# A change to a kernel

A Trainium2 kernel in raw Bass. Each change is traced through the code before it is run; then its result is given, and at the end why.

## The inputs

The reference program's inputs, by name, type and shape:

~~~text
x: float32 [16, 64, 512]
ctx_4096: float32 [16, 64, 512]
mask_BxSxS2_ff0: float32 [16, 64, 64]
g_xattn: float32 [2]
g_ffn: float32 [2]
L0_xattn_Wq: float32 [64, 64]
L0_xattn_bq: float32 [64]
L0_xattn_Wk: float32 [64, 64]
L0_xattn_bk: float32 [64]
L0_xattn_Wv: float32 [64, 64]
L0_xattn_bv: float32 [64]
L0_xattn_Wo: float32 [64, 64]
L0_xattn_bo: float32 [64]
L0_ffn_W_base: float32 [512, 512]
L0_ffn_b_base: float32 [512]
L0_ffn_W_router: float32 [8, 512]
L0_ffn_lora_A: float32 [8, 16, 512]
L0_ffn_lora_B: float32 [8, 512, 16]
L1_xattn_wq: float32 [512, 4096]
L1_xattn_wk: float32 [512, 1024]
L1_xattn_wv: float32 [512, 1024]
L1_xattn_wo: float32 [4096, 512]
L1_ffn_gate_qweight: int32 [64, 1376]
L1_ffn_gate_scales: float32 [4, 1376]
L1_ffn_gate_qzeros: int32 [4, 172]
L1_ffn_gate_g_idx: int32 [512]
L1_ffn_up_qweight: int32 [64, 1376]
L1_ffn_up_scales: float32 [4, 1376]
L1_ffn_up_qzeros: int32 [4, 172]
L1_ffn_up_g_idx: int32 [512]
L1_ffn_down_qweight: int32 [172, 512]
L1_ffn_down_scales: float32 [10, 512]
L1_ffn_down_qzeros: int32 [10, 64]
L1_ffn_down_g_idx: int32 [1376]
~~~

## The kernel

This version passes the check below. Parts that the changes do not touch are left out, as marked.

~~~python
from contextlib import ExitStack
import numpy as np
import concourse.bass as bass
from concourse import mybir
F32 = mybir.dt.float32
F32R = mybir.dt.float32r
I32 = mybir.dt.int32
U32 = mybir.dt.uint32
BF16 = mybir.dt.bfloat16
ALU = mybir.AluOpType
ACT = mybir.ActivationFunctionType
AX = mybir.AxisListType
P = 128
B, C, D = 16, 64, 512
TOK = B * C
NT = TOK // P
BT = P // C
DC = D // P
HALF = 512
NHALF = TOK // HALF
TPH = HALF // P
EPS = 1e-5
LH, LHD, WIN = 8, 8, 16
# ... lines 24 to 31 stand in the diff
GRP = NQ // NKV
PIECES = 6
INTER, PACK, BITS = 1376, 8, 4
NTI = -(-INTER // P)
GK, GD = D // 128, INTER // 128
MATS = (("gate", D, INTER, GK), ("up", D, INTER, GK), ("down", INTER, D, GD))
# ... lines 38 to 48 left out
def build_program(nc, a, out):
    with ExitStack() as top:
        def sbuf(ctx, name, shape, dt=F32):
            return ctx.enter_context(nc.sbuf_tensor(name, shape, dt))
        ps = top.enter_context(nc.psum_tensor("ps", [P, 8, 512], F32))
        x = sbuf(top, "x", [P, NT, D])
        ident = sbuf(top, "ident", [P, P])
        gate = sbuf(top, "gate", [P, 4])
# ... lines 57 to 61 left out
        g = dict(ps=ps, x=x, ident=ident, gate=gate, stats=stats, mv=mv, veps=veps, rstd=rstd, mhalf=mhalf)
# ... lines 63 to 111 left out
def piece_number(pair, odd, piece):
    return PIECES * (2 * pair + odd) + piece
# ... lines 114 to 120 left out
def piece_view(g, odd, piece, part):
    if piece in (WK, WV):
        return g["wkv" + part][:, 0 if piece == WK else 1, :, :]
    if piece in (Q01, Q23):
        half = 0 if piece == Q01 else 1
        return g["wq" + part][:, :, half * 2 * DK:(half + 1) * 2 * DK]
    half = piece - O01
    return g["wo" + part][:, odd, 2 * half:2 * half + 2, :]
def load_piece(sp, a, g, pair, odd, piece, first=False):
    if not first:
        sp.wait_ge(g["low_ready"], piece_number(pair, odd, piece) - 1)
    dst = stage_view(g, piece)
    landed = g["piece_landed"][piece % 2]
    kv, w = 2 * pair + odd, 2 * DK
    if piece in (WK, WV):
        src = a["wk" if piece == WK else "wv"].rearrange("(c p) n -> p c n", p=P)[:, :, bass.ds(kv * DK, DK)]
    elif piece in (Q01, Q23):
# ... lines 138 to 140 left out
    sp.dma_start(dst, src).then_inc(landed, 16)
def landed_count(pair, odd, piece):
    return 16 * (PIECES // 2 * (2 * pair + odd) + piece // 2 + 1)
def high_piece(act, g, pair, odd, piece):
    act.wait_ge(g["piece_landed"][piece % 2], landed_count(pair, odd, piece))
    act.activation(piece_view(g, odd, piece, "h"), stage_view(g, piece), ACT.Copy).then_inc(g["high_ready"], 1)
def low_piece(pool, g, pair, odd, piece):
    pool.wait_ge(g["high_ready"], piece_number(pair, odd, piece) + 1)
    pool.tensor_tensor(piece_view(g, odd, piece, "l"), stage_view(g, piece),
                       piece_view(g, odd, piece, "h").bitcast(F32), ALU.subtract).then_inc(g["low_ready"], 1)
def windowed_attention(nc, a, g):
    ps, x, ident, gate = g["ps"], g["x"], g["ident"], g["gate"]
    stats, mv, veps, rstd, mhalf = g["stats"], g["mv"], g["veps"], g["rstd"], g["mhalf"]
    with ExitStack() as ctx:
        def sb(name, shape, dt=F32):
            return ctx.enter_context(nc.sbuf_tensor(name, shape, dt))
        def sem(name):
            return ctx.enter_context(nc.semaphore(name))
        ctxt = sb("ctxt", [P, NT, D])
        w4 = sb("w4", [P, 4, P])
        bias = sb("bias", [P, 4])
# ... lines 162 to 171 stand in the diff
        sc = sb("sc", [P, 2, D])
        mx = sb("mx", [P, D // P, BH])
# ... lines 174 to 184 stand in the diff
        small_landed = sem("small_landed")
        tables_landed = sem("tables_landed")
        half_set = sem("half_set")
        pad_zeroed = sem("pad_zeroed")
        gate_ready = sem("gate_ready")
        spread_ready = sem("spread_ready")
        dve_step = sem("dve_step")
# ... lines 192 to 199 stand in the diff
        sc_ready = sem("sc_ready")
        fwd_done = sem("fwd_done")
# ... lines 202 to 232 stand in the diff
            xr = a["x"].rearrange("b s d -> (b s) d")
            cr = a["ctx"].rearrange("b s d -> (b s) d")
            sp.dma_start(x[:, 0, :], xr[0:P, :]).then_inc(x_landed[0], 16)
            sp.dma_start(w4[:, :, :], a["W4"].rearrange("p (j c) -> p j c", j=4)).then_inc(w4_landed, 16)
            sp.dma_start(ctxt[:, 0, :], cr[0:P, :]).then_inc(ctx_landed[0], 16)
            for i in range(1, NT):
                sp.dma_start(x[:, i, :], xr[i * P:(i + 1) * P, :]).then_inc(x_landed[i], 16)
                sp.dma_start(ctxt[:, i, :], cr[i * P:(i + 1) * P, :]).then_inc(ctx_landed[i], 16)
# ... lines 241 to 248 left out
        def _(pool):
            pool.memset(kpad[:, :, :], 0.0).then_inc(pad_zeroed, 1)
            pool.memset(vpad[:, :, :], 0.0).then_inc(pad_zeroed, 1)
            pool.memset(mhalf[:, :], -0.5).then_inc(half_set, 1)
            pool.memset(g["srow"], 0.0).then_inc(g["cleared"], 1)
            for zq in g["zq"]:
                pool.memset(zq, 0).then_inc(g["cleared"], 1)
            pool.wait_ge(half_set, 1)
# ... lines 257 to 282 stand in the diff
        def _(act):
            act.dma_start(bias[:, :], a["bias"]).then_inc(small_landed, 16)
# ... lines 285 to 337 stand in the diff
                if 0 <= m < 3:
                    scales_scalar(act, g, m, k)
        @block.vector
        def _(dve):
            chain = [0]
            def link(ins):
                chain[0] += 1
                ins.then_inc(dve_step, 1)
                dve.wait_ge(dve_step, chain[0])
            def statistics(i):
                dve.wait_ge(x_landed[i], 16)
                link(dve.bn_stats(stats[:, i, :], x[:, i, :]))
                link(dve.bn_aggr(mv[:, i, :], stats[:, i, :]))
                dve.tensor_scalar(veps[:, i:i + 1], mv[:, i, 1:2], EPS, None, ALU.add).then_inc(var_ready, 1)
# ... lines 352 to 382 stand in the diff
                    link(dve.reciprocal(rs[:, :, :], sm[:, :, :]))
                    dve.tensor_tensor(att[:, :, :, :], att[:, :, :, :],
# ... lines 385 to 405 stand in the diff
                if s + 2 < NT:
                    normalise(s + 2)
            row_variances(dve, g, st)
# ... lines 409 to 495 stand in the diff
def stat_sems(sem):
    return {n: sem(f"next_{n}") for n in ("sums_done", "aggr_done", "var_ready", "rstd_ready")}
def row_sums(dve, g, st, i):
    dve.bn_stats(g["stats"][:, i, :], g["x"][:, i, :]).then_inc(st["sums_done"], 1)
def row_variances(dve, g, st):
    dve.wait_ge(st["sums_done"], NT)
    for i in range(NT):
        last = dve.bn_aggr(g["mv"][:, i, :], g["stats"][:, i, :])
    last.then_inc(st["aggr_done"], 1)
    dve.wait_ge(st["aggr_done"], 1)
    dve.tensor_scalar(g["veps"][:, :], g["mv"][:, :, 1], EPS, None, ALU.add).then_inc(st["var_ready"], 1)
def row_scales(pool, g, st):
    pool.wait_ge(st["var_ready"], 1)
    pool.tensor_tensor(g["rstd"][:, :], g["veps"][:, :], g["mhalf"][:, :], ALU.pow).then_inc(st["rstd_ready"], 1)
def norm_rows(dve, g, n, xn, i):
    if i >= 2:
        dve.wait_ge(n["xt_done"], i - 1)
    dve.tensor_scalar(xn[:, i % 2, :], g["x"][:, i, :], g["mv"][:, i, 0:1], g["rstd"][:, i:i + 1],
                      ALU.subtract, ALU.mult).then_inc(n["xn_ready"], 1)
def norm_turn(pe, g, n, xn, banks, i):
    pe.wait_ge(n["xn_ready"], i + 1)
    if i >= len(banks):
        pe.wait_ge(n["xl_ready"], i - len(banks) + 1)
    for c in range(DC):
        last = pe.transpose(g["ps"][:, banks[i % len(banks)], c * P:(c + 1) * P], xn[:, i % 2, c * P:(c + 1) * P], g["ident"][:, :])
    last.then_inc(n["xt_done"], 1)
def norm_high(act, g, n, banks, i):
    act.wait_ge(n["xt_done"], i + 1)
    act.activation(g["xh"][:, :, i * P:(i + 1) * P], g["ps"][:, banks[i % len(banks)], :].rearrange("p (c t) -> p c t", c=DC),
                   ACT.Copy).then_inc(n["xh_ready"], 1)
def norm_low(dve, g, n, banks, i):
    dve.wait_ge(n["xh_ready"], i + 1)
    t = slice(i * P, (i + 1) * P)
    dve.tensor_tensor(g["xl"][:, :, t], g["ps"][:, banks[i % len(banks)], :].rearrange("p (c t) -> p c t", c=DC),
                      g["xh"][:, :, t].bitcast(F32), ALU.subtract).then_inc(n["xl_ready"], 1)
def norm_vector(dve, g, n, xn, banks):
    norm_rows(dve, g, n, xn, 0)
    norm_rows(dve, g, n, xn, 1)
    for i in range(2, NT):
        norm_rows(dve, g, n, xn, i)
# ... lines 536 to 541 left out
def norm_tensor(pe, g, n, xn, banks):
    for i in range(NT):
        norm_turn(pe, g, n, xn, banks, i)
def three_passes(pe, dst, lhs, rhs, chunks, first=True, final=True):
    for c in range(chunks):
        (lh, ll), (rh, rl) = lhs(c), rhs(c)
        pe.matmul(dst, lh, rh, start=(first and c == 0), stop=False)
        pe.matmul(dst, lh, rl, start=False, stop=False)
        last = pe.matmul(dst, ll, rh, start=False, stop=(final and c == chunks - 1))
# ... lines 551 to 571 left out
def scales_scalar(act, g, m, k):
    ncols = MATS[m][2]
    rows, rest, cols = g["rows"], g["rest"], slice(COL0[m], COL0[m] + ncols)
    if k == 0:
        act.wait_ge(g["scales_landed"], 48 * (m + 1))
        act.activation(rows[0:96, cols], g["srow"][0:96, 0:ncols], ACT.Copy).then_inc(g["scales_step"], 1)
    elif k == 1:
        act.wait_ge(g["rest_ready"], 2 * m + 1)
        act.activation(rows[32:64, cols], rest[32:64, 0:ncols], ACT.Copy).then_inc(g["scales_step"], 1)
        act.activation(rows[64:96, cols], rest[64:96, 0:ncols], ACT.Copy).then_inc(g["scales_step"], 1)
    else:
        act.wait_ge(g["rest_ready"], 2 * m + 2)
        act.activation(rows[64:96, cols], rest[64:96, 0:ncols], ACT.Copy).then_inc(g["parts_ready"], 1)
def scales_pool(pool, g, m, k):
    ncols = MATS[m][2]
    cols = slice(COL0[m], COL0[m] + ncols)
    before = (g["srow"] if k == 0 else g["rest"])[0:96, 0:ncols]
    pool.wait_ge(g["scales_step"], 3 * m + (1 if k == 0 else 3))
    pool.tensor_tensor(g["rest"][0:96, 0:ncols], before, g["rows"][0:96, cols], ALU.subtract).then_inc(g["rest_ready"], 1)
# ... lines 591 to 601 left out
def routed_lora(nc, a, g):
    ps, x, ident, gate = g["ps"], g["x"], g["ident"], g["gate"]
    ER = NE * RANK
    with ExitStack() as ctx:
        def sb(name, shape, dt=F32):
            return ctx.enter_context(nc.sbuf_tensor(name, shape, dt))
        def sem(name):
            return ctx.enter_context(nc.semaphore("b_" + name))
        xn = sb("b_xn", [P, 2, D])
# ... lines 611 to 631 left out
        ch, cl = g["ch"], g["cl"]
# ... lines 633 to 638 left out
        xb_ready = sem("xb_ready")
        step = sem("step")
        n = norm_sems(sem, "n")
        st = stat_sems(sem)
# ... lines 643 to 654 left out
        out_done = sem("out_done")
        x_ready = sem("x_ready")
# ... lines 657 to 674 left out
        def _(pool):
            pool.wait_ge(g["lora_landed"], 16 * LORA_LOADS)
            pool.wait_ge(wh_ready, 1)
            pool.tensor_tensor(lal[:, :, :], la_raw[:, :, :], lah[:, :, :].bitcast(F32), ALU.subtract).then_inc(wl_ready, 1)
            pool.wait_ge(wh_ready, 2)
            pool.tensor_tensor(wbl[:, :, :], wb_raw[:, :, :], wbh[:, :, :].bitcast(F32), ALU.subtract).then_inc(wl_ready, 1)
            pool.wait_ge(gb_ready, 1)
            for i in range(NT):
                pool.wait_ge(n["xn_ready"], i + 1)
                pool.tensor_tensor(x[:, i, :], x[:, i, :], gb[:, :], ALU.add).then_inc(xb_ready, 1)
            for u in range(DC * NHALF):
# ... lines 686 to 688 left out
                pool.tensor_tensor(cl[:, c, t], c_raw[:, u % 2, :], ch[:, c, t].bitcast(F32), ALU.subtract).then_inc(cl_ready, 1)
# ... lines 690 to 693 left out
        def _(act):
            act.wait_ge(g["lora_landed"], 16 * LORA_LOADS)
            act.activation(lah[:, :, :], la_raw[:, :, :], ACT.Copy).then_inc(wh_ready, 1)
            norm_scalar(act, g, n, XT)
            act.activation(wbh[:, :, :], wb_raw[:, :, :], ACT.Copy).then_inc(wh_ready, 1)
            act.activation(gb[:, :], bb[:, :], ACT.Copy, scale=gate[:, 2:3]).then_inc(gb_ready, 1)
            for h in range(NHALF):
                act.wait_ge(small_done, h + 1)
                act.activation(lgT[:, h * HALF:(h + 1) * HALF], ps[0:NE, SMALL[h], :], ACT.Copy).then_inc(small_ready, 1)
            for h in range(NHALF):
                act.wait_ge(small_done, NHALF + h + 1)
                act.activation(hT[:, h * HALF:(h + 1) * HALF], ps[:, SMALL[h], :], ACT.Copy).then_inc(small_ready, 1)
            act.wait_ge(diff_ready, 1)
            act.activation(e2[:, :], dl[:, :], ACT.Exp).then_inc(e2_ready, 1)
            for u in range(DC * NHALF):
                c, h = u % DC, u // DC
                act.wait_ge(c_landed[u % 2], 16 * (u // 2 + 1))
                act.activation(ch[:, c, h * HALF:(h + 1) * HALF], c_raw[:, u % 2, :], ACT.Copy).then_inc(ch_ready, 1)
# ... lines 712 to 714 left out
        def _(dve):
# ... lines 716 to 757 left out
            dve.tensor_tensor(dl[:, :], top8[:, :, 1], top8[:, :, 0], ALU.subtract).then_inc(diff_ready, 1)
# ... lines 759 to 778 left out
            for i in range(NT + 1):
                if i + 1 < NT:
                    widen(i + 1)
                if i < NT:
                    dve.wait_ge(wxT_done, i + 1)
                    if i >= 2:
                        dve.wait_ge(out_done, i - 1)
                    dve.tensor_tensor(hwT[:, i % 2, :], ps[:, WX, 0:P], hT[:, i * P:(i + 1) * P], ALU.mult)\
                       .then_inc(hw_ready, 1)
                if i >= 1:
                    j = i - 1
                    dve.wait_ge(out_done, i)
                    dve.wait_ge(xb_ready, i)
                    dve.scalar_tensor_tensor(x[:, j, :], ps[:, OUT[j % 4], :], gate[:, 2:3], x[:, j, :], ALU.mult, ALU.add)\
                       .then_inc(x_ready, 1)
                    dve.wait_ge(x_ready, i)
# ... lines 795 to 799 left out
        def _(pe):
# ... lines 801 to 819 left out
            def base(i):
                t = slice(i * P, (i + 1) * P)
                if i >= 4:
                    pe.wait_ge(x_ready, i - 3)
                three_passes(pe, ps[:, OUT[i % 4], :], lambda c: (g["xh"][:, c, t], g["xl"][:, c, t]),
                             lambda c: (wbh[:, c, :], wbl[:, c, :]), DC, final=False)
            def experts(i):
# ... lines 827 to 829 left out
                pe.transpose(ps[:, WX, 0:P], wx[:, i % 2, :], ident[:, :]).then_inc(wxT_done, 1)
# ... lines 831 to 833 left out
                pe.matmul(ps[:, OUT[i % 4], :], hwT[:, i % 2, :], lb[:, :], start=False, stop=True).then_inc(out_done, 1)
# ... lines 835 to 839 left out
def rotary_attention(nc, a, g):
    ps, x, ident, gate = g["ps"], g["x"], g["ident"], g["gate"]
# ... lines 842 to 847 left out
    KEYS = GROUPS * C
# ... lines 849 to 853 left out
    BANK_OF = (0, 1, 0, 1, 0)
# ... lines 855 to 866 left out
    with ExitStack() as ctx:
        def sb(name, shape, dt=F32):
            return ctx.enter_context(nc.sbuf_tensor(name, shape, dt))
        def sem(name):
            return ctx.enter_context(nc.semaphore("c_" + name))
        ch, cl = g["ch"], g["cl"]
# ... lines 873 to 878 left out
        xn = sb("c_xn", [P, 2, D])
# ... lines 880 to 888 left out
        st = stat_sems(sem)
# ... lines 890 to 910 left out
        x_ready = sem("x_ready")
        PROJ = (0, 1)
        SC, TR, PV, WO = 2, 3, (4, 5), (6, 7)
# ... lines 914 to 971 left out
        def _(act):
# ... lines 973 to 998 left out
            def exps(b, c):
                act.wait_ge(min_ready, step_number(b, c) + 1)
                for u in range(GROUPS):
                    part = s[:, c % 2, u * C:(u + 1) * C]
                    act.activation(part, part, ACT.Exp, scale=-1.0, bias=mn[:, c % 2, u:u + 1],
                                   accum_out=sm[:, c % 2, u:u + 1]).then_inc(exp_ready, 1)
            def turned(b, c):
# ... lines 1006 to 1046 left out
        def _(dve):
# ... lines 1048 to 1095 left out
            def add(b, c, last):
# ... lines 1097 to 1148 left out
        def _(pe):
            def project(b, sl, p):
                h = sl % NHALF
                count = NROT * (SLOTS2 * b + sl)
                t = slice(h * HALF, (h + 1) * HALF)
                dst = ps[:, PROJ[BANK_OF[p]], :]
                if p == 0 and sl >= 1:
                    pe.wait_ge(rope_a, count)
                elif p == 1 and sl >= 1:
                    pe.wait_ge(vl_ready, SLOTS2 * b + sl)
                elif p >= 2:
                    pe.wait_ge(rope_a, count + p - 1)
                pieces = PIECES * (2 * b + sl // NHALF)
                if p == 0:
                    pe.wait_ge(low_ready, pieces + WK + 1)
                    last = three_passes(pe, dst, lambda k: (wkvh[:, 0, k, :], wkvl[:, 0, k, :]),
                                        lambda k: (ch[:, k, t], cl[:, k, t]), DC)
                else:
                    pe.wait_ge(low_ready, pieces + (Q01 if p <= 2 else Q23) + 1)
                    cols = slice((p - 1) * DK, p * DK)
                    last = three_passes(pe, dst, lambda k: (wqh[:, k, cols], wql[:, k, cols]),
                                        lambda k: (g["xh"][:, k, t], g["xl"][:, k, t]), DC)
                last.then_inc(proj_done, 1)
            def project_v(b, sl):
# ... lines 1173 to 1177 left out
                three_passes(pe, ps[:, value_banks(b, sl)[0], :], lambda k: (wkvh[:, 1, k, :], wkvl[:, 1, k, :]),
                             lambda k: (ch[:, k, t], cl[:, k, t]), DC).then_inc(vproj_done, 1)
# ... lines 1180 to 1184 left out
            def scores(b, c):
# ... lines 1186 to 1190 left out
                dst = ps[:, SC, 0:KEYS]
# ... lines 1192 to 1198 left out
            def turn(b, c):
# ... lines 1200 to 1203 left out
                dst = ps[:, TR, 0:KEYS]
# ... lines 1205 to 1221 left out
            def project_out(b, c):
# ... lines 1223 to 1226 left out
                if c >= 2:
                    pe.wait_ge(x_ready, m - 1)
# ... lines 1229 to 1291 left out
def gate_up(nc, a, g):
    ps, x, ident, gate, h, wd = g["ps"], g["x"], g["ident"], g["gate"], g["h"], g["wd"]
    onehot, rows = g["onehot"], g["rows"]
    with ExitStack() as ctx:
        def sb(name, shape, dt=F32):
            return ctx.enter_context(nc.sbuf_tensor(name, shape, dt))
        def sem(name):
            return ctx.enter_context(nc.semaphore("d_" + name))
        xn = sb("d_xn", [P, 2, D])
# ... lines 1301 to 1316 left out
        Z, SC = (0, 1), (2, 3)
# ... lines 1318 to 1333 left out
        def _(pool):
            for u in range(UNITS):
# ... lines 1336 to 1342 left out
                pool.tensor_tensor(unit_view(wl[:, k % 4, :], t, m), unit_view(wf[:, m, :], t, m),
                                   unit_view(wh[:, k % 4, :], t, m).bitcast(F32), ALU.subtract).then_inc(wl_ready, 1)
        @block.scalar
        def _(act):
            def high(t, m):
# ... lines 1348 to 1351 left out
                act.activation(unit_view(wh[:, k % 4, :], t, m), unit_view(wf[:, m, :], t, m), ACT.Copy).then_inc(wh_ready, 1)
# ... lines 1353 to 1356 left out
            for t in range(NTI):
# ... lines 1358 to 1360 left out
                for hf in range(NHALF):
# ... lines 1362 to 1365 left out
                    act.activation(th[0:w, :], ps[0:w, GU[2 * hf], :], ACT.Tanh, scale=0.5).then_inc(th_ready, 1)
# ... lines 1367 to 1369 left out
        def _(dve):
# ... lines 1371 to 1375 left out
            def unpack(u):
# ... lines 1377 to 1383 left out
                if m == 2:
                    dst = wd[0:inner(t), t, :]
                else:
                    if t >= 1:
                        dve.wait_ge(wl_ready, 2 * (t - 1) + m + 1)
                    dst = unit_view(wf[:, m, :], t, m)
                link(dve.tensor_tensor(dst, unit_view(qn[:, :], t, m), unit_view(ps[:, Z[u % 2], :], t, m), ALU.subtract))
                dve.tensor_tensor(dst, dst, unit_view(ps[:, SC[u % 2], :], t, m), ALU.mult).then_inc(unit_ready, 1)
# ... lines 1392 to 1399 left out
            for t in range(NTI):
# ... lines 1401 to 1404 left out
                for hf in range(NHALF):
# ... lines 1406 to 1408 left out
                    dve.scalar_tensor_tensor(h[0:w, t, hf * HALF:(hf + 1) * HALF], sg[0:w, :], 0.5, ps[0:w, GU[2 * hf + 1], :],
                                             ALU.mult, ALU.mult).then_inc(h_ready, 1)
# ... lines 1411 to 1415 left out
        def _(pe):
# ... lines 1417 to 1429 left out
            def products(t, hf, m):
                w, k = inner(t), 2 * t + m
                tok = slice(hf * HALF, (hf + 1) * HALF)
                pe.wait_ge(wl_ready, k + 1)
                if t >= 1:
                    pe.wait_ge(h_ready, 2 * (t - 1) + hf + 1)
                view = lambda buf: buf[:, k % 4, :].rearrange("p (c n) -> p c n", c=DC)
                three_passes(pe, ps[0:w, GU[2 * hf + m], :], lambda c: (view(wh)[:, c, 0:w], view(wl)[:, c, 0:w]),
                             lambda c: (g["xh"][:, c, tok], g["xl"][:, c, tok]), DC).then_inc(gu_done, 1)
# ... lines 1439 to 1460 left out
def down_high(act, g, t):
    w = inner(t)
    act.activation(g["wdh"][0:w, t % 2, :], g["wd"][0:w, t, :], ACT.Copy).then_inc(g["wdh_ready"], 1)
    act.activation(g["hh"][0:w, t % 2, :], g["h"][0:w, t, :], ACT.Copy).then_inc(g["hh_ready"], 1)
# ... lines 1465 to 1474 left out
def down(nc, a, g, out):
    ps, x, gate, h, wd = g["ps"], g["x"], g["gate"], g["h"], g["wd"]
    with ExitStack() as ctx:
        def sb(name, shape, dt=F32):
            return ctx.enter_context(nc.sbuf_tensor(name, shape, dt))
        def sem(name):
            return ctx.enter_context(nc.semaphore("e_" + name))
# ... lines 1482 to 1485 left out
        out_done = sem("out_done")
# ... lines 1487 to 1507 left out
        def _(dve):
            for t in range(1, NTI):
                down_low_h(dve, g, t)
            for i in range(NT):
                dve.wait_ge(out_done, i + 1)
                dve.scalar_tensor_tensor(res[:, i, :], ps[:, i, :], gate[:, 3:4], x[:, i, :], ALU.mult, ALU.add)\
                   .then_inc(res_ready, 1)
        @block.tensor
        def _(pe):
            for t in range(NTI):
# ... lines 1518 to 1520 left out
                for i in range(NT):
                    tok = slice(i * P, (i + 1) * P)
# ... lines 1523 to 1525 left out
                    if t == NTI - 1:
                        last.then_inc(out_done, 1)
# ... lines 1528 to 1530 left out
def constants():
    f = np.float32
    pos = np.arange(C, dtype=f)
    inv = (f(1.0) / np.power(f(10000.0), np.arange(0, DK, 2, dtype=f) / f(DK))).astype(f)
    ang = inv[:, None] * pos[None, :]
    cos, sin = np.cos(ang).astype(f), np.sin(ang).astype(f)
# ... lines 1537 to 1547 stand in the diff
        "sel": sel.reshape(P, -1),
        "spread": spread.reshape(P, -1),
        "iota": np.arange(NE, dtype=f),
        "nib": (BITS * (ch % PACK)).astype(np.int32)[:, None],
        "gnum": (ch % 32).astype(f)[:, None],
    }
def block_diagonal(w):
    r = np.zeros((P, P), w.dtype)
# ... lines 1556 to 1558 left out
def kernel(**inputs):
# ... lines 1560 to 1571 left out
    arrays["bias"] = _np.stack([_np.concatenate([i["L0_xattn_b" + n]] * BT) for n in "qkvo"], axis=1)
# ... lines 1573 to 1575 left out
    for m in ("gate", "up", "down"):
        for part in ("qweight", "scales", "qzeros", "g_idx"):
            arrays[f"{m}_{part}"] = i[f"L1_ffn_{m}_{part}"]
# ... lines 1579 to 1588 left out
~~~

## The check

Each version is built for the chip and then run in the instruction-level simulator with its race detector on. The run must end, and the outputs must be finite and agree with the reference within bounds. A version can fail by a data race, a semaphore race, a deadlock, NaN or inf, wrong values, a read of memory that it has not written, or a refusal by the build. The simulator fills memory that was never written with NaN and refuses most reads of bytes that still belong to an earlier tile.

## Change 1, to the kernel above

~~~diff
--- before.py
+++ after.py
@@ -24,8 +24,8 @@
 PAD_L = WIN // 2
 TPAD = D + WIN - 1
 BH = BT * LH
-WG = P // BH
 GW = 4
+WBLOCKS = WIN // GW
 NE, RANK = 8, 16
 LORA_SCALE = 32.0 / 16.0
 NQ, NKV, DK = 32, 8, 128
@@ -162,10 +162,10 @@
         gbo = sb("gbo", [P, 1])
         graw = sb("graw", [P, 4])
         sel = sb("sel", [P, 2, 32])
-        spread_f = sb("spread_f", [P, WG, P])
-        spread = sb("spread", [P, WG, P], F32R)
+        spread_f = sb("spread_f", [P, GW, P])
+        spread = sb("spread", [P, GW, P], F32R)
         xn = sb("xn", [P, 2, D])
-        q = sb("q", [P, 2, D])
+        q = sb("q", [P, D])
         kpad = sb("kpad", [P, 2, TPAD])
         vpad = sb("vpad", [P, 3, TPAD])
         prod = sb("prod", [P, WIN, D])
@@ -174,11 +174,10 @@
         att = sb("att", [P, D // P, WIN, BH])
         sm = sb("sm", [P, D // P, BH])
         rs = sb("rs", [P, D // P, BH])
-        ath = sb("ath", [P, 2, D], F32R)
-        atl = sb("atl", [P, 2, D], F32R)
+        stack = sb("stack", [P, D // P, WBLOCKS, 2, GW * BH], F32R)
+        turned = sb("turned", [P, WBLOCKS, D], F32R)
         r = sb("r", [P, WIN, D])
         r2 = sb("r2", [P, WIN // 2, D])
-        o = sb("o", [P, D])
         x_landed = [sem(f"x_landed{i}") for i in range(NT)]
         ctx_landed = [sem(f"ctx_landed{i}") for i in range(NT)]
         w4_landed = sem("w4_landed")
@@ -192,8 +191,11 @@
         var_ready = sem("var_ready")
         rstd_ready = sem("rstd_ready")
         xn_ready = sem("xn_ready")
-        qkv_done = sem("qkv_done")
-        qkv_ready = sem("qkv_ready")
+        xb_ready = sem("xb_ready")
+        q_done = sem("q_done")
+        q_ready = sem("q_ready")
+        kv_done = sem("kv_done")
+        kv_ready = sem("kv_ready")
         prod_ready = sem("prod_ready")
         last_prod_ready = sem("last_prod_ready")
         prod_used = sem("prod_used")
@@ -202,31 +204,33 @@
         shifted = sem("shifted")
         exp_ready = sem("exp_ready")
         att_ready = sem("att_ready")
+        hi_ready = sem("hi_ready")
+        lo_ready = sem("lo_ready")
         back_done = sem("back_done")
-        ath_ready = sem("ath_ready")
-        atl_ready = sem("atl_ready")
+        turned_ready = sem("turned_ready")
         spread_done = sem("spread_done")
         r_ready = sem("r_ready")
         rsum_ready = sem("rsum_ready")
         out_done = sem("out_done")
-        o_ready = sem("o_ready")
         x_ready = sem("x_ready")
         st = stat_sems(sem)
-        S = [ps[:, 0, :], ps[:, 1, :]]
+        S, QB, M = ps[:, 0, :], ps[:, 1, :], ps[:, 7, :]
         T2 = ps[:, 2:4, :]
         T_time = T2.rearrange("p a (b g m) -> p (a b) g m", b=2, g=2)
         T_win = T2.rearrange("p a (b w h) -> p (a b) w h", b=2, w=WIN)
         RING = [ps[:, 4, :], ps[:, 5, :], ps[:, 6, :]]
-        M = ps[:, 7, :]
-        ORDER = [w + d for w in range(0, WIN // 2, 2) for d in (0, 1, WIN // 2, WIN // 2 + 1)]
-        RINGS = 2 + WIN
+        HALFW = WIN // 2
+        ORDER = [h + w + d for h in (0, HALFW) for w in range(0, GW, 2) for d in (0, 1, GW, GW + 1)]
         PARTS = WIN // GW
-        def products(eng, i, part):
+        PART_LAST = PARTS - 1
+        HEADS_AT = {5: (0, 0), 6: (0, 1), 8: (1, 0), 9: (1, 1)}
+        def products(eng, qv, i, part):
             w0 = GW * part
             k0 = kpad[:, i % 2, w0:w0 + D]
             windows = bass.AP(k0.tensor, k0.offset, [list(k0.ap[0]), [1, GW], [1, D]])
-            qb = q[:, i % 2, :].unsqueeze(1).broadcast_to([P, GW, D])
-            return eng.tensor_tensor(prod[:, w0:w0 + GW, :], qb, windows, ALU.mult)
+            return eng.tensor_tensor(prod[:, w0:w0 + GW, :], qv.unsqueeze(1).broadcast_to([P, GW, D]), windows, ALU.mult)
+        def half_windows(h):
+            return att[:, :, h * HALFW:(h + 1) * HALFW, :].rearrange("p b (j w) m -> p b j (w m)", w=GW)
         block = ctx.enter_context(nc.Block())
         @block.sync
         def _(sp):
@@ -257,26 +261,36 @@
             def scale_of_rows(i):
                 pool.wait_ge(var_ready, i + 1)
                 pool.tensor_tensor(rstd[:, i:i + 1], veps[:, i:i + 1], mhalf[:, i:i + 1], ALU.pow).then_inc(rstd_ready, 1)
+            def low_half(i, h):
+                pool.wait_ge(hi_ready, 2 * i + h + 1)
+                blocks = slice(2 * h, 2 * h + 2)
+                pool.tensor_tensor(stack[:, :, blocks, 1, :], half_windows(h), stack[:, :, blocks, 0, :].bitcast(F32),
+                                   ALU.subtract).then_inc(lo_ready, 1)
             scale_of_rows(0)
             scale_of_rows(1)
             for s in range(NT + 1):
+                i = s - 1
                 if s < NT:
-                    pool.wait_ge(qkv_ready, 3 * s + 2)
+                    pool.wait_ge(q_ready, 2 * s + 1)
+                    pool.wait_ge(kv_ready, 2 * s + 1)
                     if s >= 1:
-                        pool.wait_ge(prod_used, 4 * s)
-                    products(pool, s, PARTS - 1).then_inc(last_prod_ready, 1)
-                if s + 2 < NT:
-                    scale_of_rows(s + 2)
+                        pool.wait_ge(prod_used, 2 * s)
+                    products(pool, q[:, :], s, PART_LAST).then_inc(last_prod_ready, 1)
                 m, k = (s - 2) // 2, (s - 2) % 2
                 if 0 <= m < 3:
                     scales_pool(pool, g, m, k)
                 if s >= 1:
-                    i = s - 1
-                    for w in range(0, WIN // 2, 2):
-                        pool.wait_ge(r_ready, WIN * i + 2 * w + 4)
-                        if i >= 1 and w == 0:
+                    low_half(i, 0)
+                    low_half(i, 1)
+                if s + 2 < NT:
+                    scale_of_rows(s + 2)
+                if s >= 1:
+                    for m in range(WIN // 4):
+                        w = ORDER[4 * m]
+                        pool.wait_ge(r_ready, WIN * i + 4 * m + 4)
+                        if i >= 1 and m == 0:
                             pool.wait_ge(out_done, i)
-                        pool.tensor_tensor(r2[:, w:w + 2, :], r[:, w:w + 2, :], r[:, WIN // 2 + w:WIN // 2 + w + 2, :],
+                        pool.tensor_tensor(r2[:, 2 * m:2 * m + 2, :], r[:, w:w + 2, :], r[:, w + GW:w + GW + 2, :],
                                            ALU.add).then_inc(rsum_ready, 1)
             row_scales(pool, g, st)
         @block.scalar
@@ -285,53 +299,72 @@
             act.dma_start(graw[:, :], a["gates"].partition_broadcast(P)).then_inc(small_landed, 16)
             act.dma_start(sel[:, :, :], a["sel"].rearrange("p (a b) -> p a b", a=2)).then_inc(tables_landed, 16)
             act.dma_start(ident[:, :], a["ident"]).then_inc(tables_landed, 16)
-            act.dma_start(spread_f[:, :, :], a["spread"].rearrange("p (w c) -> p w c", w=WG)).then_inc(tables_landed, 16)
+            act.dma_start(spread_f[:, :, :], a["spread"].rearrange("p (w c) -> p w c", w=GW)).then_inc(tables_landed, 16)
             act.wait_ge(small_landed, 32)
             act.activation(gate[:, :], graw[:, :], ACT.Tanh).then_inc(gate_ready, 1)
             act.wait_ge(gate_ready, 1)
             act.activation(gbo[:, :], bias[:, 3:4], ACT.Copy, scale=gate[:, 0:1]).then_inc(gate_ready, 1)
             act.wait_ge(pad_zeroed, 2)
-            def project(i):
-                act.wait_ge(qkv_done, 3 * i + 1)
+            def keys_values(i):
+                act.wait_ge(kv_done, 2 * i + 1)
                 if i >= 2:
-                    act.wait_ge(prod_ready, (PARTS - 1) * (i - 1))
+                    act.wait_ge(prod_ready, PART_LAST * (i - 1))
                     act.wait_ge(last_prod_ready, i - 1)
-                act.activation(q[:, i % 2, :], M, ACT.Identity, bias=bias[:, 0:1]).then_inc(qkv_ready, 1)
-                act.wait_ge(qkv_done, 3 * i + 2)
                 act.activation(kpad[:, i % 2, PAD_L:PAD_L + D], RING[0], ACT.Identity, bias=bias[:, 1:2])\
-                   .then_inc(qkv_ready, 1)
-                act.wait_ge(qkv_done, 3 * i + 3)
+                   .then_inc(kv_ready, 1)
+                act.wait_ge(kv_done, 2 * i + 2)
                 if i >= 3:
                     act.wait_ge(r_ready, WIN * (i - 2))
                 act.activation(vpad[:, i % 3, PAD_L:PAD_L + D], RING[1], ACT.Identity, bias=bias[:, 2:3])\
-                   .then_inc(qkv_ready, 1)
-            def output(i):
-                act.wait_ge(out_done, i + 1)
+                   .then_inc(kv_ready, 1)
+            def queries(i):
+                act.wait_ge(q_done, i + 1)
                 if i >= 1:
-                    act.wait_ge(x_ready, i)
-                act.activation(o[:, :], M, ACT.Identity, bias=gbo[:, 0:1], scale=gate[:, 0:1]).then_inc(o_ready, 1)
-            project(0)
+                    act.wait_ge(last_prod_ready, i)
+                act.activation(q[:, :], QB, ACT.Identity, bias=bias[:, 0:1]).then_inc(q_ready, 1)
+                act.activation(QB, QB, ACT.Identity, bias=bias[:, 0:1]).then_inc(q_ready, 1)
+            def biased(i):
+                act.wait_ge(xn_ready, i + 1)
+                act.wait_ge(gate_ready, 2)
+                act.activation(x[:, i, :], x[:, i, :], ACT.Identity, bias=gbo[:, 0:1]).then_inc(xb_ready, 1)
+            def high_half(i, h):
+                if i >= 1:
+                    act.wait_ge(back_done, 2 * (i - 1) + h + 1)
+                act.activation(stack[:, :, 2 * h:2 * h + 2, 0, :], half_windows(h), ACT.Copy).then_inc(hi_ready, 1)
+            def turned_half(i, h):
+                act.wait_ge(back_done, 2 * i + h + 1)
+                if i >= 1:
+                    act.wait_ge(spread_done, WIN * (i - 1) + HALFW * (h + 1))
+                act.activation(turned[:, 2 * h:2 * h + 2, :], T2, ACT.Copy).then_inc(turned_ready, 1)
+            def scores_out(i, grp):
+                act.wait_ge(prod_used, 2 * i + grp + 1)
+                if i >= 1 and grp == 0:
+                    act.wait_ge(fwd_done, i)
+                act.activation(sc[:, grp, :], S, ACT.Copy).then_inc(sc_ready, 1)
+            keys_values(0)
+            queries(0)
             act.wait_ge(tables_landed, 48)
             act.activation(spread[:, :, :], spread_f[:, :, :], ACT.Copy).then_inc(spread_ready, 1)
-            for s in range(NT + 2):
-                if 1 <= s <= NT:
+            for s in range(NT + 1):
+                i = s - 1
+                if s >= 1:
                     act.wait_ge(shifted, s)
                     act.activation(att[:, :, :, :], att[:, :, :, :], ACT.Exp, scale=float(LHD) ** -0.5)\
                        .then_inc(exp_ready, 1)
-                if s >= 2:
-                    output(s - 2)
                 if s + 1 < NT:
-                    project(s + 1)
-                if 1 <= s <= NT:
-                    act.wait_ge(back_done, s)
-                    if s >= 2:
-                        act.wait_ge(spread_done, WIN * (s - 1))
-                    act.activation(ath[:, :, :], T2, ACT.Copy).then_inc(ath_ready, 1)
+                    keys_values(s + 1)
+                if s >= 1:
+                    act.wait_ge(att_ready, s)
+                    high_half(i, 0)
+                    high_half(i, 1)
+                    turned_half(i, 0)
+                    turned_half(i, 1)
                 if s < NT:
-                    act.wait_ge(prod_used, 4 * (s + 1))
-                    if s >= 1:
-                        act.wait_ge(fwd_done, s)
-                    act.activation(sc[:, :, :], ps[:, 0:2, :], ACT.Copy).then_inc(sc_ready, 1)
+                    scores_out(s, 0)
+                    scores_out(s, 1)
+                    if s + 1 < NT:
+                        queries(s + 1)
+                    biased(s)
                 m, k = (s - 1) // 2, (s - 1) % 2
                 if k == 0 and 1 <= m <= 3:
                     scales_scalar(act, g, m - 1, 2)
@@ -352,31 +385,37 @@
             def normalise(i):
                 dve.wait_ge(rstd_ready, i + 1)
                 if i >= 2:
-                    dve.wait_ge(qkv_done, 3 * (i - 2) + 1)
+                    dve.wait_ge(q_done, i - 1)
                 dve.tensor_scalar(xn[:, i % 2, :], x[:, i, :], mv[:, i, 0:1], rstd[:, i:i + 1],
                                   ALU.subtract, ALU.mult).then_inc(xn_ready, 1)
             def part_of_products(i, part):
+                if part == 0:
+                    dve.wait_ge(q_ready, 2 * i + 2)
+                    dve.wait_ge(kv_ready, 2 * i + 1)
                 if i >= 1:
-                    dve.wait_ge(prod_used, 4 * (i - 1) + part + 1)
-                products(dve, i, part).then_inc(prod_ready, 1)
+                    dve.wait_ge(prod_used, 2 * (i - 1) + part // 2 + 1)
+                products(dve, QB, i, part).then_inc(prod_ready, 1)
+            def add_output(i):
+                dve.wait_ge(out_done, i + 1)
+                dve.wait_ge(xb_ready, i + 1)
+                dve.scalar_tensor_tensor(x[:, i, :], M, gate[:, 0:1], x[:, i, :], ALU.mult, ALU.add).then_inc(x_ready, 1)
+                dve.wait_ge(x_ready, i + 1)
+                row_sums(dve, g, st, i)
             statistics(0)
             normalise(0)
             statistics(1)
             normalise(1)
             for s in range(NT + 2):
+                i = s - 1
                 if 1 <= s <= NT:
                     dve.wait_ge(fwd_done, s)
                     link(dve.tensor_reduce(mx[:, :, :], T_win.rearrange("p b w h -> p b h w"), AX.X, ALU.max))
                     if s >= 2:
-                        dve.wait_ge(back_done, s - 1)
+                        dve.wait_ge(lo_ready, 2 * i)
                     dve.tensor_tensor(att[:, :, :, :], T_win, mx[:, :, :].unsqueeze(2).broadcast_to([P, D // P, WIN, BH]),
                                       ALU.subtract).then_inc(shifted, 1)
                 if s < NT:
-                    dve.wait_ge(qkv_ready, 3 * (s + 1))
                     part_of_products(s, 0)
-                    part_of_products(s, 1)
-                if s + 2 < NT:
-                    statistics(s + 2)
                 if 1 <= s <= NT:
                     dve.wait_ge(exp_ready, s)
                     link(dve.tensor_reduce(sm[:, :, :], att[:, :, :, :].rearrange("p b w h -> p b h w"), AX.X, ALU.add))
@@ -385,21 +424,19 @@
                                       rs[:, :, :].unsqueeze(2).broadcast_to([P, D // P, WIN, BH]), ALU.mult)\
                        .then_inc(att_ready, 1)
                 if s < NT:
+                    part_of_products(s, 1)
+                if s >= 2:
+                    add_output(s - 2)
+                if s < NT:
                     part_of_products(s, 2)
+                if s + 2 < NT:
+                    statistics(s + 2)
                 if 1 <= s <= NT:
-                    dve.wait_ge(ath_ready, s)
-                    dve.tensor_tensor(atl[:, :, :], T2, ath[:, :, :].bitcast(F32), ALU.subtract).then_inc(atl_ready, 1)
-                if s >= 2:
-                    i = s - 2
-                    dve.wait_ge(o_ready, i + 1)
-                    dve.tensor_tensor(x[:, i, :], x[:, i, :], o[:, :], ALU.add).then_inc(x_ready, 1)
-                    dve.wait_ge(x_ready, i + 1)
-                    row_sums(dve, g, st, i)
-                if 1 <= s <= NT:
-                    i = s - 1
                     for n, w in enumerate(ORDER):
                         if i >= 1 and n % 4 == 0:
                             dve.wait_ge(rsum_ready, 4 * (i - 1) + n // 4 + 1)
+                        if n == 0:
+                            dve.wait_ge(kv_ready, 2 * i + 2)
                         dve.wait_ge(spread_done, WIN * i + n + 1)
                         dve.tensor_tensor(r[:, w, :], RING[(2 + n) % 3], vpad[:, i % 3, w:w + D], ALU.mult)\
                            .then_inc(r_ready, 1)
@@ -409,87 +446,100 @@
         @block.tensor
         def _(pe):
             pe.wait_ge(w4_landed, 16)
-            def project(i):
-                pe.wait_ge(xn_ready, i + 1)
-                if i >= 3:
-                    pe.wait_ge(o_ready, i - 2)
-                pe.matmul(M, w4[:, 0, :], xn[:, i % 2, :], start=True, stop=True).then_inc(qkv_done, 1)
+            def keys_values(i):
                 pe.wait_ge(ctx_landed[i], 16)
                 if i >= 3:
                     pe.wait_ge(r_ready, WIN * (i - 2))
                 for j in (1, 2):
-                    pe.matmul(RING[j - 1], w4[:, j, :], ctxt[:, i, :], start=True, stop=True).then_inc(qkv_done, 1)
-            def reduce_heads(i, part):
-                if part < PARTS - 1:
-                    pe.wait_ge(prod_ready, (PARTS - 1) * i + part + 1)
-                else:
-                    pe.wait_ge(last_prod_ready, i + 1)
-                if i >= 1 and part == 0:
-                    pe.wait_ge(sc_ready, i)
-                for u in (2 * part, 2 * part + 1):
-                    dst = S[u // 4][32 * (u % 4):32 * (u % 4) + 32, :]
-                    pe.matmul(dst, sel[:, 0, :], prod[:, 2 * u, :], start=True, stop=False)
-                    last = pe.matmul(dst, sel[:, 1, :], prod[:, 2 * u + 1, :], start=False, stop=True)
-                last.then_inc(prod_used, 1)
-            def output(i, pairs=range(WIN // 4)):
-                if i + 2 < NT:
-                    pe.wait_ge(qkv_ready, 3 * (i + 2) + 1)
-                for pair in pairs:
+                    pe.matmul(RING[j - 1], w4[:, j, :], ctxt[:, i, :], start=True, stop=True).then_inc(kv_done, 1)
+            def queries(i):
+                pe.wait_ge(xn_ready, i + 1)
+                if i >= 1:
+                    pe.wait_ge(prod_ready, PART_LAST * i)
+                pe.matmul(QB, w4[:, 0, :], xn[:, i % 2, :], start=True, stop=True).then_inc(q_done, 1)
+            def reduce_heads(i, half, e):
+                if e == 0:
+                    if half == 0:
+                        pe.wait_ge(prod_ready, PART_LAST * i + 2)
+                    else:
+                        pe.wait_ge(prod_ready, PART_LAST * (i + 1))
+                        pe.wait_ge(last_prod_ready, i + 1)
+                    if half == 1:
+                        pe.wait_ge(sc_ready, 2 * i + 1)
+                    elif i >= 1:
+                        pe.wait_ge(sc_ready, 2 * i)
+                for u in range(4):
+                    last = pe.matmul(S[32 * u:32 * u + 32, :], sel[:, e, :], prod[:, HALFW * half + 2 * u + e, :],
+                                     start=(e == 0), stop=(e == 1))
+                if e == 1:
+                    last.then_inc(prod_used, 1)
+            def output(i):
+                if i >= 1:
+                    pe.wait_ge(x_ready, i)
+                for pair in range(WIN // 4):
                     pe.wait_ge(rsum_ready, 4 * i + pair + 1)
                     for w in (2 * pair, 2 * pair + 1):
                         last = pe.matmul(M, w4[:, 3, :], r2[:, w, :], start=(w == 0), stop=(w == WIN // 2 - 1))
-                if WIN // 4 - 1 in pairs:
-                    last.then_inc(out_done, 1)
+                last.then_inc(out_done, 1)
             def scores_turned(i):
-                pe.wait_ge(sc_ready, i + 1)
+                pe.wait_ge(sc_ready, 2 * i + 2)
+                if i >= 1:
+                    pe.wait_ge(turned_ready, 2 * i)
                 for b in range(D // P):
                     for grp in range(2):
                         last = pe.transpose(T_time[:, b, grp, :], sc[:, grp, b * P:(b + 1) * P], ident[:, :])
                 last.then_inc(fwd_done, 1)
-            project(0)
+            def turn_back(i, h):
+                pe.wait_ge(lo_ready, 2 * i + h + 1)
+                if h == 1:
+                    pe.wait_ge(turned_ready, 2 * i + 1)
+                for j in range(2):
+                    for b in range(D // P):
+                        last = pe.transpose(T2[:, j, b * P:(b + 1) * P],
+                                            stack[:, b, 2 * h + j, :, :].rearrange("p e m -> p (e m)").bitcast(F32), ident[:, :])
+                last.then_inc(back_done, 1)
+            def spread_window(i, n):
+                w = ORDER[n]
+                if n < 3:
+                    pe.wait_ge(kv_ready, 2 * min(i + 3, NT))
+                    pe.wait_ge(turned_ready, 2 * i + 1)
+                    if i >= 1:
+                        pe.wait_ge(r_ready, WIN * i)
+                else:
+                    pe.wait_ge(r_ready, WIN * i + n - 2)
+                if n == HALFW:
+                    pe.wait_ge(turned_ready, 2 * i + 2)
+                pe.matmul(RING[(2 + n) % 3], spread[:, w % GW, :], turned[:, w // GW, :], start=True, stop=True)\
+                  .then_inc(spread_done, 1)
+            keys_values(0)
+            queries(0)
             pe.wait_ge(tables_landed, 48)
             for s in range(NT + 2):
-                if s > NT:
-                    output(NT - 1, (2, 3))
-                    continue
+                i = s - 1
                 if s >= 2:
                     output(s - 2)
-                if s < NT:
-                    reduce_heads(s, 0)
-                    reduce_heads(s, 1)
                 if s + 1 < NT:
-                    project(s + 1)
-                if s >= 1:
-                    pe.wait_ge(att_ready, s)
-                    for grp in range(2):
-                        for b in range(D // P):
-                            last = pe.transpose(T2[:, grp, b * P:(b + 1) * P],
-                                                att[:, b, grp * WG:(grp + 1) * WG, :].rearrange("p w h -> p (w h)"), ident[:, :])
-                    last.then_inc(back_done, 1)
-                if s < NT:
-                    reduce_heads(s, 2)
-                    reduce_heads(s, 3)
-                if s >= 1:
-                    i = s - 1
+                    keys_values(s + 1)
+                if 1 <= s <= NT:
+                    turn_back(i, 0)
                     if i == 0:
                         pe.wait_ge(spread_ready, 1)
-                    pe.wait_ge(atl_ready, s)
-                    for n, w in enumerate(ORDER):
-                        if n < 3:
-                            pe.wait_ge(qkv_ready, 3 * min(s + 2, NT))
-                        if n >= 3:
-                            pe.wait_ge(r_ready, WIN * i + n - 2)
-                        elif i >= 1:
-                            pe.wait_ge(r_ready, WIN * i)
-                        pe.matmul(RING[(2 + n) % 3], spread[:, w % WG, :], ath[:, w // WG, :], start=True, stop=False)
-                        pe.matmul(RING[(2 + n) % 3], spread[:, w % WG, :], atl[:, w // WG, :], start=False, stop=True)\
-                          .then_inc(spread_done, 1)
-                        if n == WIN // 2 and s < NT:
+                    for n in range(3):
+                        spread_window(i, n)
+                    turn_back(i, 1)
+                    for n in range(3, WIN):
+                        spread_window(i, n)
+                        if s < NT and n in HEADS_AT:
+                            reduce_heads(s, *HEADS_AT[n])
+                        if n == 11 and s + 1 < NT:
+                            queries(s + 1)
+                        if n == 12 and s < NT:
                             scores_turned(s)
-                        if s == NT and n in (10, 14):
-                            output(NT - 1, (n // 4 - 2,))
-                else:
-                    scores_turned(s)
+                if s == 0:
+                    for n in sorted(HEADS_AT):
+                        reduce_heads(0, *HEADS_AT[n])
+                    queries(1)
+                    scores_turned(0)
 def norm_sems(sem, tag):
     names = ("xn_ready", "xt_done", "xh_ready", "xl_ready")
     return {n: sem(f"{tag}_{n}") for n in names}
@@ -1537,11 +1587,12 @@
     rope = np.concatenate([np.concatenate([cos, cos]), np.concatenate([-sin, sin])], axis=1)
     ch = np.arange(P)
     sel = np.zeros((P, 2, 2 * BH), f)
-    spread = np.zeros((P, WG, P), f)
+    spread = np.zeros((P, GW, P), f)
     for e in range(2):
         sel[ch, e, e * BH + ch // LHD] = 1
-    for w in range(WG):
-        spread[w * BH + ch // LHD, w, ch] = 1
+    for part in range(2):
+        for w in range(GW):
+            spread[(part * GW + w) * BH + ch // LHD, w, ch] = 1
     return {
         "ident": np.eye(P, dtype=f),
         "rope": rope,
~~~

### Trace

1. Hunks in order.
 - Constants: `WG` (128 // 16 = 8) goes and `WBLOCKS = 4` comes; `GW` stays 4.
 - Buffers: `spread_f` and `spread` become [P, 4, P]; `q` has one slot; `ath`, `atl` and `o` go; `stack` and `turned` come.
 - Semaphores: `qkv_*` splits into `q_*` and `kv_*`; `xb_ready`, `hi_ready`, `lo_ready` and `turned_ready` come; `ath_ready`, `atl_ready` and `o_ready` go.
 - PSUM: `S` is bank 0 alone, `QB` bank 1, `T2` banks 2 and 3, `RING` banks 4 to 6, `M` bank 7. `ORDER` and `HEADS_AT` set a new order.
 - GpSimd: `low_half` makes low parts in `stack`; the r2 pairs are re-indexed.
 - ScalarE: projection splits into `keys_values` and `queries`; `biased`, `high_half`, `turned_half` and `scores_out` come.
 - VectorE: products read `QB`; `add_output` adds straight from `M`.
 - TensorE: projection splits, heads are reduced half by half, turning back is per half, and one spread matmul per window replaces two.
 - Host: `spread` becomes [P, 4, P] with two partition halves.

2. Space, per partition. `stack` is 4·4·2·64·4 = 8192 bytes and `turned` is 4·512·4 = 8192. Removed: `ath` and `atl` 4096 each, `q` 2048, `o` 2048, `spread_f` and `spread` 2048 each. That is 16384 added and 16384 removed, so the total does not move.

3. Does the stacked layout match the new table? `turn_back` turns `stack[:, b, 2 * h + j, :, :]` flattened as (e m), so the partition after the turn is e·64 + w·16 + m. The host sets rows `(part * GW + w) * BH + ch // LHD`, which is the same number. One matmul therefore sums high and low parts. For h = 1, `half_windows(1)` covers windows 8 to 15, blocks 2 and 3, and `turned[:, w // GW, :]` picks those.

4. Operand legality. `products(dve, QB, ...)` has one PSUM tensor input and one SBUF input; the Trainium skill's PSUM page allows at most one from PSUM on VectorE. GpSimd is given `q[:, :]` in SBUF, not `QB`, as the page requires. ScalarE writes `QB` as fp32, a 4-byte type. `add_output` has `M` in PSUM and `x` in SBUF. All of these are allowed.

5. Bank 1 lifetime. TensorE `queries(i)` waits `prod_ready` at 3·i, so VectorE has read `QB` for tile i−1 three times. VectorE part 0 waited `q_ready` at 2(i−1)+2, which follows both ScalarE activations of that tile. For i = 1 the value is 3, for i = 7 it is 21. The ScalarE pair reads `QB` and then rewrites it in place, the read being first. `q` itself is guarded by `last_prod_ready, i`.

6. Banks 4 and 5: what orders a new key and value projection behind ScalarE's reading of the previous one? The TensorE writer is:
 `pe.wait_ge(ctx_landed[i], 16)`, then only `if i >= 3: pe.wait_ge(r_ready, WIN * (i - 2))`, then `pe.matmul(RING[j - 1], w4[:, j, :], ctxt[:, i, :], ...)`.
 The ScalarE reader is `act.activation(kpad[...], RING[0], ...)` after `kv_done` at 2i+1, then `vpad` from `RING[1]` after 2i+2.

7. TensorE's first trip by hand.
 - It waits `w4_landed`, and `keys_values(0)` waits `ctx_landed[0]` and writes banks 4 and 5, `kv_done` = 2.
 - `queries(0)` waits `xn_ready` 1, which comes from VectorE, and writes bank 1.
 - It waits `tables_landed` 48, three DMA completions.
 - Loop s = 0: `s >= 2` is false; `s + 1 < NT` is true, so `keys_values(1)` runs at once. It waits `ctx_landed[1]`, a DMA, and writes banks 4 and 5 again.

 Up to this point no TensorE wait is on `kv_ready`, `q_ready`, `prod_ready` or anything that follows a ScalarE activation. `xn_ready` 1 follows `rstd_ready` and `var_ready`, which are VectorE and GpSimd work. The tables are DMAs that ScalarE starts before its activations.

8. ScalarE meanwhile. It waits `small_landed` 32, runs two gate activations, waits `pad_zeroed` 2 (two large GpSimd memsets), and only then reads bank 4 and bank 5. Nothing on TensorE knows when those reads end. The writes of `keys_values(1)` to banks 4 and 5 are unordered with the reads of tile 0's keys and values. Should TensorE win, `kpad[:, 0]` receives tile 1's keys; should they overlap, it is a bank collision, which the PSUM page says is not arbitrated.

9. Did the removed code close this? Before, `reduce_heads(0, 0)` stood ahead of `project(1)`. It waits `prod_ready` 1, and VectorE had waited `qkv_ready` 3, which is after all three ScalarE reads. The change moves `keys_values(s + 1)` ahead of every head reduction, and the wait goes with that move.

10. Is it only the first trip? At s = 1, `keys_values(2)` comes after `scores_turned(0)`, which waits `sc_ready` 2. `scores_out(0, ...)` follows `keys_values(1)` in ScalarE's FIFO queue, so banks 4 and 5 were read by then. At s = 2, `spread_window(0, n)` has already waited `kv_ready` at 2·3 = 6, covering tile 2. At s = 7 no new projection is issued. So the hole is tile 1 over tile 0 alone.

11. Remaining places, for a block. GpSimd at s = 1 needs `prod_used` 2, given at the end of TensorE's s = 0. TensorE's `turn_back(0, 0)` needs `lo_ready` 1, through `hi_ready` 1 and `att_ready` 1, each issued ahead of what depends on TensorE's later windows. ScalarE's `scores_out(s, 0)` needs the reduction at n = 6, after `turned_half(i, 1)` in its own order; TensorE's n = 8 waits `turned_ready` 2i+2, which those already gave. `queries(s + 1)` at n = 11 needs `prod_ready` 3(s+1), issued by VectorE before its r loop. No cycle shows.

12. Banks 2 and 3: `turn_back(i, 0)` follows `lo_ready`, hence VectorE's reads of `T_win`; half 1 waits `turned_ready` 2i+1; `scores_turned(s)` waits 2s. Bank 7: `output(i)` waits `x_ready, i`. Each new `x` write by `biased` waits `xn_ready, i + 1`, after the statistics and normalisation reads.

13. Weighing. Layout, space, operands and the rest of the order hold on the printed lines. The one fault is at the start: TensorE's `keys_values(1)` rewrites banks 4 and 5 with no semaphore behind ScalarE's reading of tile 0. The race is present in the order graph on every schedule, whatever the timing, and a detector that follows semaphores should report it early. Wrong keys would be its consequence, met later. The forecast is a data race on PSUM banks 4 and 5.

Verdict before the run: it fails with a data race (chance of passing: 4 in 100).

### Result

The version failed with a data race.

~~~text
PsumBankConflict: PSUM bank conflict (core 0): PE WRITE(ps) and the earlier Activation READ(ps) both use PSUM bank 4, partitions 0-31, and nothing orders them: the earlier instruction is Activation instruction #8 and engine PE is only synchronized with Activation instructions through #0.
Prior Instruction I-283 : ACT Activation wait:S[kv_done]>=1 out=[dt.float32@kpad_set+8:[[1054, 128], [1, 512]]] in=[dt.float32@ps_set+2048:[[4096, 128], [1, 512]], dt.float32@bias_set+1:[[4, 128], [1, 1]], 1, 0] func=ActivationFunctionType.Identity  update:S[kv_ready]++1
Current Instruction I-1121 :  PE Matmult wait:S[ctx_landed1]>=16 out=[dt.float32@ps_set+2048:[[4096, 128], [1, 512]]] in=[dt.float32@ctxt_set+512:[[4096, 128], [1, 512]], dt.float32@w4_set+128:[[512, 128], [1, 128]]] start_tensor_calc=True stop_tensor_calc=True tile_size=(128, 128) tile_position=(0, 0)  update:S[kv_done]++1
~~~

## Trying a fix

Steps 6 to 10 found this fault. PE's matmul behind `ctx_landed1` is `keys_values(1)`; I-283 is ScalarE's read of bank 4 for tile 0, which raises `kv_ready`. A repair can put both tile 0 reads ahead of that matmul: `kv_ready` at 2·i, inside TensorE's `keys_values`, covers banks 4 and 5.

~~~diff
--- before.py
+++ after.py
@@ -449,4 +449,6 @@
             def keys_values(i):
                 pe.wait_ge(ctx_landed[i], 16)
+                if i >= 1:
+                    pe.wait_ge(kv_ready, 2 * i)
                 if i >= 3:
                     pe.wait_ge(r_ready, WIN * (i - 2))
~~~

For i = 1 the count is 2, raised by ScalarE's `keys_values(0)`, which needs only `kv_done` 2 and the start-up work, so no cycle arises. For i = 2 the count 4 comes from ScalarE's s = 0; later counts were already awaited in `spread_window`. Both banks are closed and no space is added. What remains is a second fault hidden by this early stop; a walk over banks 0 to 3, 6 and 7 shows none. Chance of passing: 90 in 100.

The patched version passed the check.

The patched version passed in the simulator and was not run on a chip. The patch cures the fault. The wait at i = 1 supplies the missing order; from i = 2 on, the order already held, so the added waits bring no new one. It gives up only the unguarded overlap of TensorE's tile 1 projections with ScalarE's tile 0 reads, and leaves the change's order of work standing. No other printed place needs the same mend.

## Why change 1 failed

A TensorE write into a PSUM bank and quadrant must be ordered behind another engine's last read of that bank and quadrant. Before the change, the head reduction ahead of the next projection carried that order through VectorE, as step 9 says.

A chip would be exposed too: the Trainium skill's PSUM page says a TensorE write against a ScalarE access of one bank and quadrant at once is not arbitrated and raises an error. Not run on a chip.

The trace in hindsight. The forecast of the trace was right. Steps 6 to 8 decided it, and step 9 names the lost protection correctly; the bank, the pair of engines and the tile all match the message.

Step 10's conclusion that "the hole is tile 1 over tile 0 alone" stands: for tile 2, `sc_ready` 2 follows `keys_values(1)` on ScalarE; for tile 3, `kv_ready` 6 has been waited, with tile 2's reads inside it.

The pass of the patched version settles the doubts of steps 3, 5, 11 and 12 for the simulator: layout, bank 1, deadlock and banks 2, 3 and 7. Step 2's sum rests on printed shapes.

To carry over. When a TensorE projection into a reused PSUM bank is moved ahead of other work, list every wait TensorE has made by then on each trip, the first ones included, and check that one of them follows the other engine's last read of that bank.
